# A change to a kernel

A Trainium2 kernel in raw Bass. Each change is traced through the code before it is run; then its result is given, and at the end why.

## The inputs

From the reference program:

~~~python
kernel_name = 'mk_gnn_preln_d4_gnn_r32_fa12d4'
~~~

The reference program's inputs, by name, type and shape:

~~~text
x: float32 [3125, 128]
src: int32 [100000]
dst: int32 [100000]
edge_attr_64: float32 [100000, 64]
edge_type_4: int32 [100000]
edge_weight: float32 [100000]
edge_weight1: float32 [100000, 1]
node_vec1: float32 [3125, 1]
L1_gnn_W: float32 [128, 128]
L1_gnn_att_src: float32 [8, 16]
L1_gnn_att_dst: float32 [8, 16]
L1_gnn_bias: float32 [128]
L2_gnn_W1: float32 [4, 128, 128]
L2_gnn_b1: float32 [128]
L2_gnn_W2: float32 [4, 128, 128]
L2_gnn_b2: float32 [128]
L2_gnn_W3: float32 [4, 128, 128]
L2_gnn_b3: float32 [128]
L3_gnn_Wq: float32 [128, 128]
L3_gnn_bq: float32 [128]
L3_gnn_Wk: float32 [128, 128]
L3_gnn_bk: float32 [128]
L3_gnn_Wv: float32 [128, 128]
L3_gnn_bv: float32 [128]
L3_gnn_We: float32 [64, 8]
L3_gnn_be: float32 [8]
L3_gnn_Wc1: float32 [1, 32]
L3_gnn_bc1: float32 [32]
L3_gnn_Wc2: float32 [32, 8]
L3_gnn_bc2: float32 [8]
L3_gnn_Wd1: float32 [1, 16]
L3_gnn_bd1: float32 [16]
L3_gnn_Wd2: float32 [16, 8]
L3_gnn_bd2: float32 [8]
L3_gnn_Wo: float32 [128, 128]
L3_gnn_bo: float32 [128]
L3_gnn_gamma: float32 [128]
L3_gnn_beta: float32 [128]
~~~

## The kernel

This version passes the check below. Parts that the changes do not touch are left out, as marked.

~~~python
import concourse.bass as bass
from concourse import mybir
from contextlib import ExitStack
F32 = mybir.dt.float32
I32 = mybir.dt.int32
BF16 = mybir.dt.bfloat16
ALU = mybir.AluOpType
ACT = mybir.ActivationFunctionType
AXX = mybir.AxisListType.X
P = 128
N = 3125
D = 128
W = -(-N // P)
NP = W * P
E = 100000
SB = 8
EC = -(-E // (P * 16)) * 16
TE = -(-E // P)
TILE_COLS = -(-TE // P) * P
# ... lines 20 to 22 left out
HEADS = 8
C = D // HEADS
# ... lines 25 to 28 left out
PSUM_BANK = 512
# ... lines 30 to 32 left out
T = TG * CH
SLOTS = T * P
L = TG * P
RS = 4
TYPES = 4
CAPS = (7, 3, 2, 2, 2, 2, 1, 1, 1, 1, 1, 1)
KD = len(CAPS)
S = sum(CAPS)
HT = -(-W * S // CH) * CH
TT = HT + T
BLOCK = TYPES * P
SHARES = 16
# ... lines 45 to 47 left out
THETA = (0.5, 0.3, 0.2, 0.1)
class Chain:
    def __init__(self, engine, sem):
        self.engine, self.sem, self.n = engine, sem, 0
    def __call__(self, instruction):
        instruction.then_inc(self.sem, 1)
        self.n += 1
        self.engine.wait_ge(self.sem, self.n)
class Core:
    def __init__(self, nc):
        self.nc, self.held, self.spent = nc, [], []
    def sb(self, ctx, name, shape, dt=F32):
        return ctx.enter_context(self.nc.sbuf_tensor(name, shape, dt))
    def sem(self, name):
        handle = self.nc.alloc_semaphore(name=name)
        self.held[-1].append(handle)
        return handle
# ... lines 65 to 74 left out
                def _(pool):
                    for handle in k.spent:
                        pool.sem_clear(handle)
# ... lines 78 to 81 left out
def in_one_block(k, *stages):
    with k.nc.Block() as block:
        engines = {"sync": block.sync, "gpsimd": block.gpsimd, "vector": block.vector,
                   "scalar": block.scalar, "tensor": block.tensor}
        for name in engines:
            bodies = [stage[name] for stage in stages if name in stage]
            if bodies:
                @engines[name]
                def _(engine):
                    for body in bodies:
                        body(engine)
def bc(ap, shape):
    return ap.to_broadcast(shape)
# ... lines 95 to 99 left out
def setup(k, io):
# ... lines 101 to 103 left out
    with nc.Block() as block:
        @block.sync
        def _(sp):
            full = N // P
            sp.wait_ge(s_v, 1)
            sp.dma_start(k.x[:, 0:full, :], rows_in(io["x"][0:full * P, :])).then_inc(s_load, 16)
            sp.dma_start(k.x[0:N - full * P, full, :], io["x"][full * P:N, :]).then_inc(s_load, 16)
            sp.wait_ge(s_load, 32)
        @block.gpsimd
        def _(pool):
            pool.iota(k.iota[:, :], [[1, P]], base=0, channel_multiplier=0,
                      allow_small_or_imprecise_dtypes=True).then_inc(s_io, 1)
            pool.iota(k.pid[:, :], [[1, 1]], base=0, channel_multiplier=1,
                      allow_small_or_imprecise_dtypes=True).then_inc(s_io, 1)
        @block.vector
        def _(v):
# ... lines 120 to 122 left out
            v.wait_ge(s_io, 2)
            v.tensor_scalar(k.ident[:, :], k.iota[:, :], k.pid[:, 0:1], None, ALU.is_equal).then_inc(s_id, 1)
            v.tensor_scalar(k.before[:, :], k.iota[:, :], k.pid[:, 0:1], None, ALU.is_gt).then_inc(s_id, 1)
            v.wait_ge(s_id, 2)
            v.tensor_copy(k.ident16[:, :], k.ident[:, :]).then_inc(s_id, 1)
# ... lines 128 to 134 stand in the diff
        stat = k.sb(ctx, f"{tag}_stat", [P, W, 6])
        root = k.sb(ctx, f"{tag}_root", [P, 2, W])
        s_v, s_var, s_std, s_ld = (k.sem(f"{tag}_{name}") for name in ("v", "var", "std", "loaded"))
        of = lambda n: stat[:, :, n]
        with nc.Block() as block:
            @block.vector
            def _(v):
                step = Chain(v, s_v)
                for w in range(W):
                    v.bn_stats(stat[:, w, :], src[:, w, :]).then_inc(s_v, 1)
# ... lines 145 to 153 left out
                step(v.reciprocal(root[:, 0, :], root[:, 1, :]))
                for w in range(W):
                    v.tensor_scalar(dst[:, w, :], src[:, w, :], stat[:, w, MEAN:MEAN + 1], root[:, 0, w:w + 1],
                                    ALU.subtract, ALU.mult).then_inc(s_v, 1)
                step.n += W
# ... lines 159 to 170 stand in the diff
                act.activation(root[:, 1, :], root[:, 0, :], ACT.Sqrt, bias=k.eps[:, 0:1],
                               scale=1.0 / D).then_inc(s_std, 1)
def load_by_edge(sp, tile, src, sem):
    full, some = 112, P - 1
    sp.dma_start(tile[0:full, :], src[0:full * EC].rearrange("(p e) -> p e", e=EC)).then_inc(sem, 16)
    sp.dma_start(tile[full:some, :], src[full * EC:some * EC].rearrange("(p e) -> p e", e=EC)).then_inc(sem, 16)
    sp.dma_start(tile[some:P, 0:E - some * EC], src[some * EC:E].rearrange("(p e) -> p e", p=1)).then_inc(sem, 16)
LOADS_BY_EDGE = 3
def load_tiles(sp, rows, src, sem):
    whole, more = TE // P * P, TE - 1
    sp.dma_start(rows[:, 0:TE // P, :], src[0:whole * P].rearrange("(c q e) -> q c e", q=P, e=P)).then_inc(sem, 16)
# ... lines 182 to 186 left out
def places(k, tag, ctx, key, buckets, pos, idle, whole_tiles, start=None, bank=0, ready=None, first=None, spread=None,
# ... lines 188 to 196 left out
    tiles = k.sb(ctx, f"{tag}_tiles", [P, buckets], I32)
# ... lines 198 to 205 left out
        step = Chain(v, s_v)
# ... lines 207 to 257 left out
    def tensor(pe):
        pe.wait_ge(s_count, buckets + 1)
        pe.matmul(k.ps[bank][:, 0:buckets], k.ones[:, :], count[:, :], start=True, stop=True)
        pe.matmul(k.ps[bank + 1][:, 0:buckets], k.before[:, :], count[:, :], start=True, stop=True)\
            .then_inc(s_sum, 1)
# ... lines 263 to 265 left out
    within, at = room[:, 0:EC], room[:, EC:2 * EC]
# ... lines 267 to 322 left out
    def tensor(pe):
        pe.wait_ge(s_diag, 1)
        pe.matmul(k.ps[6][:, 0:P], k.ones[:, :], diag[:, :], start=True, stop=True).then_inc(s_row, 1)
        pe.wait_ge(s_tail, W + 1)
        pe.wait_ge(s_link, 1)
        pe.matmul(k.ps[7][:, 0:W], diag[:, :], tail[:, :], start=True, stop=True).then_inc(s_base, 1)
    return {"ranks": ranks, "spread": spread, "tensor": tensor}
def send_edges(pool, s_out, rec, pos, table, base=0):
# ... lines 331 to 346 left out
    node, wgt, rows, rows1 = edges
# ... lines 348 to 350 left out
        dst = k.sb(ctx, "flag_dst", [P, EC])
        back = k.sb(ctx, "flag_back", [P, EC])
        steps_back = k.sb(ctx, "steps_back", [P, 1])
        s_z, s_dst, s_ld, s_cv, s_back, s_n = (k.sem("edge_pads_set"), k.sem("dst_loaded"), k.sem("edges_loaded"),
                                               k.sem("flag_v"), k.sem("steps_back_counted"),
                                               k.sem("steps_back_summed"))
        pads = slice(E - (P - 1) * EC, EC)
        last = P - 1
# ... lines 359 to 376 left out
        def tensor(pe):
            pe.wait_ge(s_back, 1)
            pe.matmul(k.ps[6][:, 0:1], k.ones[:, :], steps_back[:, 0:1], start=True, stop=True).then_inc(s_n, 1)
# ... lines 380 to 391 left out
            load_tiles(sp, rows[:, 1, :, :], io["dst"], s_ld)
            load_tiles(sp, rows[:, 0, :, :], io["src"], s_ld)
# ... lines 394 to 398 left out
    node, wgt, rows, rows1 = edges
# ... lines 400 to 403 left out
    sorted_i = [nc.dram_tensor(f"sorted_{name}", [P * EC], I32).ap() for name in ("src", "dst", "type")]
    sorted_f = [nc.dram_tensor(f"sorted_{name}", [P * EC], F32).ap() for name in ("weight", "weight1")]
    with ExitStack() as ctx:
        rec = k.sb(ctx, "sort_rec", [P, EC, F])
        dist = k.sb(ctx, "sort_dist", [P, EC])
# ... lines 409 to 411 left out
        tmp = k.sb(ctx, "sort_tmp", [P, EC], I32)
# ... lines 413 to 417 left out
        s_own, s_v, s_pos, s_list, s_back, s_kept, s_st, s_fin, s_z, s_w1 = (
            k.sem(f"sort_{name}") for name in ("own_made", "v", "places_made", "listed", "read_back", "kept",
                                               "stored", "reloaded", "dist_cleared", "dist_loaded"))
# ... lines 421 to 459 left out
        def tensor(pe):
            half["tensor"](pe)
            whole["tensor"](pe)
# ... lines 463 to 509 left out
    per = 2 * PAIRS * CHUNKS
# ... lines 511 to 516 left out
    s_z, s_w = k.sem("attr_cleared"), k.sem("attr_weights_loaded")
    s_at = [k.sem(f"attr_loaded{q}") for q in range(2)]
    s_tr, s_cp, s_mm, s_ev = (k.sem(f"attr_{name}") for name in ("transposed", "copied", "terms_done", "terms_kept"))
    s_st = [k.sem(f"attr_terms_stored{q}") for q in range(2)]
# ... lines 521 to 526 left out
    C7 = TILE_COLS // P
# ... lines 528 to 560 left out
    def tensor(pe, first, last):
        if first == 0:
            pe.wait_ge(s_w, 48)
            transposes(pe, 0)
        for c in range(first, last):
            if c + 1 < chunks:
                transposes(pe, c + 1)
            products(pe, c)
# ... lines 569 to 652 left out
        sp.nop(nofuse=True)
# ... lines 654 to 662 left out
    node, wgt, rows, rows1 = edges
# ... lines 664 to 666 left out
        tmp = k.sb(ctx, "src_tmp", [P, EC], I32)
# ... lines 668 to 691 left out
        s_hot, s_used, s_sum, s_row, s_back, s_crow, s_out = (
            k.sem(f"count_{name}") for name in ("hot", "used", "window_summed", "row_copied", "turned", "turn_kept",
                                                "stored"))
        s_sent = k.pool_dma_sems("src_sent")
        banks = [(b, b * PSUM_BANK, min(PSUM_BANK, NP - b * PSUM_BANK)) for b in range(-(-NP // PSUM_BANK))]
        B = len(banks)
        per = PSUM_BANK // P
        C7 = TILE_COLS // P
# ... lines 700 to 869 left out
        def sync(sp):
            attr["sync"](sp)
            sp.sem_inc(s_out, 16)
            with sp.Fori(0, W - KD) as b:
                sp.wait_ge(s_crow, (b + 2) * B)
                sp.nop(nofuse=True)
                sp.dma_start(k.counts[:, :, bass.ds(b * P + KD * P, P)].rearrange("w p d -> p w d"), crow[:, :, :])\
                    .then_inc(s_out, 16)
            sp.wait_ge(s_out, 16 * (W - KD) + 16)
# ... lines 879 to 886 left out
    def sync(sp):
        sp.wait_ge(s_p, 2)
        view = table.rearrange("(c p e) r -> c p e r", c=CH, e=TT // CH)
        for c in range(CH):
            sp.dma_start(view[c], pad[:, :, :]).then_inc(s_out, 16)
        sp.wait_ge(s_out, 16 * CH)
    return {"gpsimd": gpsimd, "sync": sync}
def dist_terms(k, io, ctx, dist):
    H1 = 16
    wd1 = k.sb(ctx, "wd1_all", [P, H1])
    bd1 = k.sb(ctx, "bd1_all", [P, H1])
    wd2 = k.sb(ctx, "wd2_all", [P, H1 * HEADS])
# ... lines 899 to 937 stand in the diff
    return ap.rearrange("p (g c) -> p g c", c=CH)
def visits(k, ctx, tiles):
    win = k.sb(ctx, "visit_window", [P, T])
    win_src = k.win_src
# ... lines 942 to 954 left out
    def vector(v):
        step = Chain(v, s_v)
# ... lines 957 to 962 left out
        for b in range(1, W):
            mask = past[:, b % 2, :]
# ... lines 965 to 987 left out
        loc = node[:, 0, :]
# ... lines 989 to 1004 left out
    tmp = k.sb(ctx, "last_tmp", [P, 3, W])
# ... lines 1006 to 1008 left out
        step = Chain(v, s_v)
# ... lines 1010 to 1030 left out
    def tensor(pe):
        pe.matmul(k.ps[7][:, 0:W], k.before[:, :], k.deg[:, :], start=True, stop=True)
        pe.matmul(k.ps[7][:, P:P + W], k.ones[:, :], k.deg[:, :], start=True, stop=True).then_inc(s_pe, 1)
    return {"vector": vector, "tensor": tensor}
def conservation(k, io, ctx):
    HC = 32
# ... lines 1037 to 1039 left out
    nv = k.sb(ctx, "cons_node_vec", [P, W, 1])
    hid = k.sb(ctx, "cons_hidden", [P, HC, W])
    s_z, s_ld, s_v, s_lin, s_sig = (k.sem("cons_cleared"), k.sem("cons_loaded"), k.sem("cons_v"),
# ... lines 1043 to 1045 left out
    loads = [(wc1[:, 0, :], flat("L3_gnn_Wc1")), (wc1[:, 1, :], io["L3_gnn_bc1"].partition_broadcast(P)),
             (wc2[:, :, :].rearrange("p a b -> p (a b)"), flat("L3_gnn_Wc2")),
             (bc2[:, :], io["L3_gnn_bc2"].partition_broadcast(P)),
             (nv[:, 0:full, :], rows_in(io["node_vec1"][0:full * P, :])),
             (nv[0:N - full * P, full, :], io["node_vec1"][full * P:N, :])]
    def sync(sp):
        sp.wait_ge(s_z, 1)
# ... lines 1053 to 1060 stand in the diff
        step(v.tensor_tensor(hid[:, :, :], bc(nv[:, :, 0].unsqueeze(1), wide), bc(wc1[:, 0, :].unsqueeze(2), wide),
                             ALU.mult))
        step(v.tensor_tensor(hid[:, :, :], hid[:, :, :], bc(wc1[:, 1, :].unsqueeze(2), wide), ALU.add))
        step(v.tensor_scalar(hid[:, :, :], hid[:, :, :], 0.0, None, ALU.max))
        step(v.tensor_copy(k.cons[:, :, :], bc(bc2[:, :].unsqueeze(2), [P, HEADS, W])))
        for j in range(HC):
            for hd in range(HEADS):
                if j > 0:
                    v.wait_ge(s_v, 4 + (j - 1) * HEADS + hd + 1)
                v.scalar_tensor_tensor(k.cons[:, hd, :], hid[:, j, :], wc2[:, j, hd:hd + 1], k.cons[:, hd, :],
                                       ALU.mult, ALU.add).then_inc(s_v, 1)
        v.wait_ge(s_v, 4 + HC * HEADS)
        v.nop(nofuse=True).then_inc(s_lin, 1)
    def scalar(act):
# ... lines 1075 to 1081 stand in the diff
    step(v.scalar_tensor_tensor(loc[:, 0:T], win[:, :], -float(P), buf[:, :, 1], ALU.mult, ALU.add))
    step(v.memset(loc[:, T:], -1.0))
    step(v.tensor_copy(extra[:, 0:T], buf[:, :, 2]))
    step(v.memset(extra[:, T:], 0.0))
    tile = win[0:1, :].rearrange("p (n g) -> p n g", g=G)
# ... lines 1087 to 1090 left out
@own_semaphores
def window_sums(k, tag, stream, shares, own_rows, sum_rows, own, sums, loads=(), stored=None, beside=None):
    steps = T // (R * G)
    with ExitStack() as ctx:
        zero = k.sb(ctx, f"{tag}_zero", [1, PSUM_BANK])
        hot = k.sb(ctx, f"{tag}_hot", [P, R, G, P])
        rows = k.sb(ctx, f"{tag}_rows", [P, R, G, D])
        s_z = k.sem(f"{tag}_zero_set")
        s_hot, s_used, s_row, s_msg = ([k.sem(f"{tag}_{name}{r}") for r in range(R)] for name in
                                       ("hot", "summed", "streamed", "messages"))
        s_node, s_ld = k.pool_dma_sems(f"{tag}_of_nodes", 1)[0], k.sem(f"{tag}_loads")
# ... lines 1102 to 1166 left out
class OwnRows:
    PARTS = 5
    def __init__(self, k, tag, loop, den, own, rows, bias):
        self.k, self.loop, self.den, self.own, self.rows, self.bias = k, loop, den, own, rows, bias
# ... lines 1171 to 1175 left out
        less, step = Chain(v, self.s_less), Chain(v, self.s_den)
# ... lines 1177 to 1187 left out
        k, U = self.k, W // self.PARTS
        at = slice(n * U, (n + 1) * U)
        mine = self.rows[:, at, :].rearrange("p w (h c) -> p w h c", c=C)
# ... lines 1191 to 1200 left out
def project(k, tag, src, weights, cols, keep, store=None):
    U = PSUM_BANK // P
# ... lines 1203 to 1206 left out
        s_tr, s_cp, s_mm, s_kept, s_out = (k.sem(f"{tag}_transposed"), k.sem(f"{tag}_copied"), k.sem(f"{tag}_product"),
                                           k.sem(f"{tag}_kept"), k.sem(f"{tag}_stored"))
        def scalar(act):
            for g, windows in enumerate(groups):
                act.wait_ge(s_tr, g + 1)
                if g >= 2:
                    act.wait_ge(s_mm, groups[g - 1][0])
                n = len(windows)
                act.copy(src_t[:, g % 2, 0:n, :], k.ps[g % 2][:, 0:n * P].rearrange("p (a b) -> p a b", b=P))\
                    .then_inc(s_cp, 1)
        def vector(v):
            for w in range(W):
                v.wait_ge(s_mm, w + 1)
                keep(v, w, k.ps[2 + w % K][:, 0:cols]).then_inc(s_kept, 1)
            v.wait_ge(s_kept, W)
# ... lines 1222 to 1238 left out
        def sync(sp):
            sent = []
            for windows in groups:
                sp.wait_ge(s_kept, windows[-1] + 1)
                for to, what in store(windows[0], windows[-1] + 1):
                    sp.dma_start(to, what).then_inc(s_out, 16)
                    sent.append(what)
            sp.wait_ge(s_out, 16 * len(sent))
# ... lines 1247 to 1251 left out
def vector_steps(k, tag, steps, loads=(), stores=()):
    nc = k.nc
    s_ld, s_v, s_st = k.sem(f"{tag}_loads"), k.sem(f"{tag}_v"), k.sem(f"{tag}_stores")
    done = {}
    with nc.Block() as block:
        @block.vector
        def _(v):
            step = Chain(v, s_v)
            if loads:
                v.wait_ge(s_ld, 16 * len(loads))
            if steps is not None:
                steps(v, step)
            done["n"] = step.n
        @block.sync
        def _(sp):
            for dst, src in loads:
                sp.dma_start(dst, src).then_inc(s_ld, 16)
            if stores and steps is not None:
                sp.wait_ge(s_v, done["n"])
            for dst, src in stores:
# ... lines 1272 to 1327 stand in the diff
        v.tensor_tensor(wall[:, :, 1:P], dst[:, :, 1:P], dst[:, :, 0:P - 1], ALU.not_equal).then_inc(s_wall, 1)
        v.tensor_tensor(wall[:, :, 0:1], dst[:, :, 0:1], last[:, :].unsqueeze(2), ALU.not_equal).then_inc(s_wall, 1)
        v.wait_ge(s_wall, 3)
        v.tensor_scalar(wall[:, :, :], wall[:, :, :], -BIG, None, ALU.mult).then_inc(s_wall, 1)
        for f in range(2):
            for c in range(C7):
                ins = v.tensor_scalar(mask[:, f, c, :], dst[:, c, :], end[:, f, c:c + 1], -BIG, ALU.not_equal, ALU.mult)
        ins.then_inc(s_wall, 1)
    def sync(sp):
        whole = T // P
        sp.wait_ge(s_wall, 5)
        for to, what in ((k.loc_rows, turned), (k.dst_rows, dst), (k.wall_rows, wall),
                         (k.end_rows[0], mask[:, 0, :, :]), (k.end_rows[1], mask[:, 1, :, :])):
            sp.dma_start(to[0:whole * P, :].rearrange("(c q) e -> q c e", q=P), what[:, 0:whole, :]).then_inc(s_st, 16)
# ... lines 1342 to 1348 stand in the diff
    def __init__(self, k, ctx, edge, wide):
        self.k, self.edge, self.wide = k, edge, wide
        self.first = [sum(CAPS[:b]) for b in range(KD + 1)]
        self.near = k.sb(ctx, "pair_staged", [P, 2, S, RS])
# ... lines 1353 to 1355 left out
        self.s_near, self.s_hot, self.s_used, self.s_kept = (
            k.sem(f"pair_{name}") for name in ("staged", "hot", "summed", "kept"))
        self.s_st = [k.sem(f"pair_stored{q}") for q in range(self.STORES)]
# ... lines 1359 to 1362 left out
    def bank(self, b):
# ... lines 1364 to 1375 left out
    def sums(self, pe, a, q, p):
# ... lines 1377 to 1400 left out
        sp.nop(nofuse=True)
# ... lines 1402 to 1412 left out
    at = 0
# ... lines 1414 to 1419 left out
def edge_rows(k, tag, table_src, cols_src, by_dst, cols_dst, consume, finish, turned, keep_rows=None, pick=None,
              picked=None, beside=None):
    steps = T // (R * G)
    AHEAD = R - 1
    with ExitStack() as ctx:
        a = k.sb(ctx, f"{tag}_by_src", [P, R, G, cols_src])
        st = k.sb(ctx, f"{tag}_st", [P, R, G], I32)
        loc = k.sb(ctx, f"{tag}_loc", [P, R, G * P], BF16)
# ... lines 1428 to 1430 left out
        s_st, s_loc, s_kept = ([k.sem(f"{tag}_{name}{r}") for r in range(R)] for name in ("staged", "loc_loaded", "kept"))
# ... lines 1432 to 1604 left out
    def __init__(self, k, tag, ctx, kept_from, top_from, mask=None):
        self.k, self.kept_from, self.top_from = k, kept_from, top_from
        self.wall = k.sb(ctx, f"{tag}_wall", [P, P + L + 1])
        self.top = k.sb(ctx, f"{tag}_top", [P, 1 + P + L])
        self.kept = k.sb(ctx, f"{tag}_kept", [P, P + L])
        self.mask = k.sb(ctx, f"{tag}_masks", [P, 2, L], BF16)[:, :, :] if mask is None else mask
        self.rows = k.sb(ctx, f"{tag}_rows", [1, 6, HEADS, CH])
# ... lines 1612 to 1633 left out
    def load(self, sp, i):
        rows = lambda table: table.rearrange("(c t) e -> t c e", c=CH)[bass.ds(i, 1), :, :]\
            .rearrange("a c e -> (a c) e").unsqueeze(1).to_broadcast([CH, HEADS, P])
        sp.wait_ge(self.s_wall, i * 16 + 16)
        sp.nop(nofuse=True)
        sp.dma_start(self.wall[:, bass.ds(i * P + P, P)], rows(self.k.wall_rows)).then_inc(self.s_wall, 16)
# ... lines 1640 to 1644 left out
        step = Chain(v, self.s_v)
# ... lines 1646 to 1652 left out
    def turn(self, pe, i, par):
        k = self.k
        pe.wait_ge(self.s_ready, i + 1)
        pe.wait_ge(self.s_kept, i + 1)
        pe.wait_ge(self.s_scan, i + 2)
        pe.nop(nofuse=True)
        pe.transpose(k.ps[6][:, 0:P], self.kept_from[:, 1 - par, :], k.ident[:, :])
        pe.transpose(k.ps[7][:, 0:P], self.top_from[:, (1 - par) % self.top_from.shape[1], :], k.ident[:, :]).then_inc(self.s_turned, 1)
# ... lines 1661 to 1672 left out
        step = Chain(v, self.s_carry)
        v.wait_ge(self.s_ends, 32)
        later, earlier = slice(1, CH), slice(0, CH - 1)
# ... lines 1676 to 1693 left out
        step = Chain(v, self.s_v)
        step.n = 3 + len({id(self.kept_from), id(self.top_from)})
# ... lines 1696 to 1702 left out
        both = lambda make: [make(f).then_inc(self.s_v, 1) for f in range(2)]
# ... lines 1704 to 1712 left out
        later, earlier = slice(1, CH), slice(0, CH - 1)
# ... lines 1714 to 1729 left out
        ins = v.tensor_copy(self.flat(VAL + f).rearrange("p (c h) -> p c h", h=HEADS),
                            self.rows[0:1, IN + f, :, :].rearrange("p h c -> p c h"))
# ... lines 1732 to 1734 left out
        self.k, self.turned, self.sums, self.to = k, turned, sums, Turned.PIECES
# ... lines 1736 to 1749 left out
        turned, step = self.turned, Chain(v, self.s_v)
# ... lines 1751 to 1759 left out
        rows = turned.rows
# ... lines 1761 to 1776 left out
        k, turned = self.k, self.turned
# ... lines 1778 to 1781 left out
class ToSlots:
    U = 3
    STEPS = TG // U
    def __init__(self, k, tag, src, dst, banks):
        self.k, self.src, self.dst, self.banks = k, src, dst.rearrange("p t h -> p (t h)"), banks
        self.s_tr, self.s_cp = k.sem(f"{tag}_turned_back"), k.sem(f"{tag}_by_slot")
    def turn(self, pe, n):
        U, PL = self.U, len(self.banks)
        if n >= PL:
            pe.wait_ge(self.s_cp, n - PL + 1)
        for u in range(U):
            ins = pe.transpose(self.k.ps[self.banks[n % PL]][:, u * P:(u + 1) * P],
                               self.src[:, (n * U + u) * P:(n * U + u + 1) * P], self.k.ident[:, :])
        ins.then_inc(self.s_tr, 1)
    def part(self, n):
        U = self.U
        return (self.dst[:, n * (U * P):(n + 1) * (U * P)], self.k.ps[self.banks[n % len(self.banks)]][:, 0:U * P])
    def take_by_scalar(self, act, n):
        act.wait_ge(self.s_tr, n + 1)
        act.copy(*self.part(n)).then_inc(self.s_cp, 1)
    def take_by_vector(self, v, n):
# ... lines 1803 to 1855 stand in the diff
    window = [b for b in range(KD) for _ in range(CAPS[b])]
    banks = [(c, c * PSUM_BANK, min(PSUM_BANK, COLS - c * PSUM_BANK)) for c in range(-(-COLS // PSUM_BANK))]
    B = len(banks)
    with ExitStack() as ctx:
        heavy = k.sb(ctx, "near_heavy", [P, W, S, RS])
        light = k.sb(ctx, "near_light", [P, T, RS])
        at = k.sb(ctx, "near_at", [P, 2, W, S], BF16)
        over = k.sb(ctx, "near_over", [P, 3, T])
        iota = k.sb(ctx, "near_iota", [P, P], BF16)
        wide = k.sb(ctx, "near_iota_wide", [P, NP], mybir.dt.float16)
# ... lines 1866 to 1871 left out
        s_ld, s_io, s_v, s_hot, s_used, s_over, s_oused, s_sum, s_row, s_add, s_deg = (
            k.sem(f"near_{name}") for name in ("list_loaded", "iota", "steps", "hot", "used", "over_hot", "over_used",
                                               "summed", "row_copied", "added", "degrees"))
        s_st = [k.sem(f"near_stored{q}") for q in range(2)]
# ... lines 1876 to 1973 left out
        def sync(sp):
# ... lines 1975 to 1979 left out
            def store(a, q, i):
                sp.wait_ge(s_row, a * B + 3 * B)
                sp.nop(nofuse=True)
                sp.dma_start(k.counts[bass.ds(a, 1), :, 0:COLS].rearrange("a p d -> (a p) d"), row[:, q, :])\
                    .then_inc(s_st[q], 16)
            over_src(sp, store)
            for q in range(2):
                sp.wait_ge(s_st[q], 16 * len(range(q, W, 2)) + 16)
# ... lines 1988 to 2040 stand in the diff
    wide = [P, W, D]
    SLOPE = 0.2
    AD = 2 * HEADS
    t_src = nc.dram_tensor("l1_by_src", [NP, D + HEADS], F32).ap()
    kept = nc.dram_tensor("l1_rows", [T // G, P, G, D], F32).ap()
    with ExitStack() as outer:
# ... lines 2047 to 2049 left out
        s_c = k.sem("l1_score_steps")
        turned = Turned(k, "l1_turned", outer, e, top)
        before = outer.enter_context(ExitStack())
        edge = k.sb(before, "pair_edges", [P, W * S, RS])
        pair_iota = k.sb(before, "pair_iota", [P, BLOCK])
        with ExitStack() as ctx:
# ... lines 2056 to 2059 left out
            loads = [(w[:, :], io["L1_gnn_W"]),
# ... lines 2061 to 2066 left out
            tmp = k.sb(ctx, "l1_tmp", [P, W, D])
# ... lines 2068 to 2078 left out
        slots = lambda ring, par, r: ring[:, par, r * G * HEADS:(r + 1) * G * HEADS].rearrange("p (g h) -> p g h", h=HEADS)
# ... lines 2080 to 2102 left out
                def vector(v):
                    shares.less(v)
                    shares.sum_up(v)
                    for n in range(ToSlots.STEPS):
                        to_den.take_by_vector(v, n)
                def scalar(act):
                    shares.exps(act)
                    for n in range(ToSlots.STEPS):
                        to_share.take_by_scalar(act, n)
                    for n in range(ToSlots.STEPS):
                        to_m.take_by_scalar(act, n)
# ... lines 2114 to 2123 left out
                def sync(sp):
                    sp.wait_ge(to_m.s_cp, ToSlots.STEPS)
                    sp.dma_start(rows_of(0), m).then_inc(s_st, 16)
                    sp.wait_ge(to_den.s_cp, ToSlots.STEPS)
                    sp.dma_start(rows_of(1), den).then_inc(s_st, 16)
# ... lines 2129 to 2144 left out
def layer_relational(k, io):
    nc = k.nc
    SLOPE = 0.01
    ROUNDS = 3
    U = PSUM_BANK // P
    RING = 6
    groups = [range(w, min(w + U, W)) for w in range(0, W, U)]
    STEPS = KD * len(groups)
    SUPERS = T // (R * G)
    slots = list(range(len(groups) - 1, STEPS - len(groups)))
    after = [slots[n * len(slots) // SHARES] for n in range(SHARES)]
    table = nc.dram_tensor("l2_table", [NP, TYPES * D], F32).ap()
# ... lines 2157 to 2235 left out
            def load(m):
                b, c = divmod(m % STEPS, len(groups))
                a0, a1 = groups[c][0], groups[c][-1] + 1
                if m >= RING:
                    sp.wait_ge(s_dense, m - RING + 1)
                sp.dma_start(ring[:, m % RING, 0:(a1 - a0) * BLOCK],
                             k.pairs[b, :, a0:a1, :].rearrange("p a c -> p (a c)")).then_inc(s_ld[m % RING], 16)
# ... lines 2243 to 2355 left out
def layer_attention(k, io, out):
    nc = k.nc
    t_q = nc.dram_tensor("l3_q", [NP, D], F32).ap()
    with ExitStack() as outer:
        t_h, t_x = (nc.dram_tensor(f"l3_{name}", [NP, D], F32).ap() for name in ("h", "x"))
# ... lines 2361 to 2447 left out
                def tensor(pe):
                    shares.ends_turned(pe)
                    pe.wait_ge(shares.s_sum, Turned.PIECES + 1)
                    for n in range(ToSlots.STEPS):
                        back.turn(pe, n)
                def sync(sp):
                    for a, b in zip(parts, parts[1:]):
                        sp.wait_ge(back.s_cp, b)
                        sp.dma_start(k.node_rows[1].rearrange("(p t) h -> p t h", p=P)[:, a * PART:b * PART, :],
                                     by_slot[:, a * PART:b * PART, :]).then_inc(s_st, 16)
                    for to, what in ((h, rows_in(t_h)), (x_rows, rows_in(t_x))):
                        sp.dma_start(to, what).then_inc(s_again, 16)
                    sp.wait_ge(s_again, 32)
# ... lines 2461 to 2576 left out
~~~

## The check

Each version is built for the chip and then run in the instruction-level simulator with its race detector on. The run must end, and the outputs must be finite and agree with the reference within bounds. A version can fail by a data race, a semaphore race, a deadlock, NaN or inf, wrong values, a read of memory that it has not written, or a refusal by the build. The simulator fills memory that was never written with NaN and refuses most reads of bytes that still belong to an earlier tile.

## Change 1, to the kernel above

~~~diff
--- before.py
+++ after.py
@@ -128,7 +128,7 @@
             v.wait_ge(s_id, 3)
             v.wait_ge(s_ones, 2)
 @own_semaphores
-def layernorm(k, tag, src, dst, relu=True, loads=()):
+def layernorm(k, tag, src, dst, relu=True, loads=(), ahead=None):
     nc = k.nc
     EVEN, ODD, MEAN, DIFF = 1, 4, 0, 3
     with ExitStack() as ctx:
@@ -159,12 +159,15 @@
                 v.wait_ge(s_v, step.n)
                 if relu:
                     step(v.tensor_scalar(dst[:, :, :], dst[:, :, :], 0.0, None, ALU.max))
-            if loads:
+            if loads or ahead is not None:
                 @block.sync
                 def _(sp):
+                    if ahead is not None:
+                        ahead(sp)
                     for to, what in loads:
                         sp.dma_start(to, what).then_inc(s_ld, 16)
-                    sp.wait_ge(s_ld, 16 * len(loads))
+                    if loads:
+                        sp.wait_ge(s_ld, 16 * len(loads))
             @block.scalar
             def _(act):
                 act.wait_ge(s_var, 1)
@@ -899,39 +902,40 @@
     bd2 = k.sb(ctx, "bd2_all", [P, HEADS])
     hid = k.sb(ctx, "dist_hidden", [P, 2, EC])
     dterm = k.sb(ctx, "dist_term", [P, HEADS, EC])
-    s_w, s_h, s_ac, s_st = (k.sem("dist_weights_loaded"), k.sem("hidden_ready"), k.sem("dist_steps"),
-                            k.sem("dist_stored"))
+    s_w, s_hid, s_ac, s_st = (k.sem("dist_weights_loaded"), k.sem("dist_hidden_made"), k.sem("dist_steps"),
+                              k.sem("dist_stored"))
     flat = lambda name: io[name].rearrange("a b -> (a b)").partition_broadcast(P)
     vec = lambda name: io[name].partition_broadcast(P)
     loads = [(wd1, flat("L3_gnn_Wd1")), (bd1, vec("L3_gnn_bd1")), (wd2, flat("L3_gnn_Wd2")), (bd2, vec("L3_gnn_bd2"))]
-    steps = HEADS * (H1 + 1)
+    def hidden(act, units):
+        for j in units:
+            if j == 0:
+                act.wait_ge(s_w, 16 * len(loads))
+            if j >= 2:
+                act.wait_ge(s_ac, HEADS * (j - 1))
+            act.activation(hid[:, j % 2, :], dist, ACT.Relu, bias=bd1[:, j:j + 1], scale=wd1[:, j:j + 1]).then_inc(s_hid, 1)
     def vector(v):
-        v.wait_ge(s_w, 16 * len(loads))
-        for h in range(HEADS):
-            v.tensor_copy(dterm[:, h, :], bc(bd2[:, h:h + 1], [P, EC])).then_inc(s_ac, 1)
-        done = HEADS
         for j in range(H1):
-            if j >= 2:
-                v.wait_ge(s_ac, HEADS * j)
-            v.tensor_scalar(hid[:, j % 2, :], dist, wd1[:, j:j + 1], bd1[:, j:j + 1],
-                            ALU.mult, ALU.add).then_inc(s_h, 1)
-            v.wait_ge(s_h, j * 2 + 1)
-            v.tensor_scalar(hid[:, j % 2, :], hid[:, j % 2, :], 0.0, None, ALU.max).then_inc(s_h, 1)
-            v.wait_ge(s_h, j * 2 + 2)
+            v.wait_ge(s_hid, j + 1)
             for h in range(HEADS):
-                v.wait_ge(s_ac, done - HEADS + 1)
-                v.scalar_tensor_tensor(dterm[:, h, :], hid[:, j % 2, :],
-                                       wd2[:, j * HEADS + h:j * HEADS + h + 1],
-                                       dterm[:, h, :], ALU.mult, ALU.add).then_inc(s_ac, 1)
-                done += 1
+                weight = wd2[:, j * HEADS + h:j * HEADS + h + 1]
+                if j == 0:
+                    ins = v.tensor_scalar(dterm[:, h, :], hid[:, 0, :], weight, bd2[:, h:h + 1], ALU.mult, ALU.add)
+                else:
+                    v.wait_ge(s_ac, (j - 1) * HEADS + h + 1)
+                    ins = v.scalar_tensor_tensor(dterm[:, h, :], hid[:, j % 2, :], weight, dterm[:, h, :],
+                                                 ALU.mult, ALU.add)
+                ins.then_inc(s_ac, 1)
     def load(sp):
         for to, what in loads:
             sp.dma_start(to[:, :], what).then_inc(s_w, 16)
     def store(sp):
-        sp.wait_ge(s_ac, steps)
+        sp.wait_ge(s_ac, HEADS * H1)
         sp.dma_start(k.dist_terms, dterm[:, :, :]).then_inc(s_st, 16)
+    def stored(sp):
         sp.wait_ge(s_st, 16)
-    return {"sync": load, "vector": vector}, {"sync": store}
+    return {"load": load, "vector": vector, "scalar": hidden, "store": store, "stored": stored, "units": H1,
+            "room": dterm[:, :, :].rearrange("p h e -> p (h e)"), "left": (s_st, 16)}
 def by_step(ap):
     return ap.rearrange("p (c g) -> p g c", c=CH)
 def in_loop_order(ap):
@@ -1053,8 +1057,9 @@
         with k.nc.allow_non_contiguous_dma(reason="one number for each node, once"):
             for dst, src in loads:
                 sp.dma_start(dst, src).then_inc(s_ld, 16)
+    def clear(v):
+        v.memset(nv[:, :, :], 0.0).then_inc(s_z, 1)
     def vector(v):
-        v.memset(nv[:, :, :], 0.0).then_inc(s_z, 1)
         v.wait_ge(s_ld, 16 * len(loads))
         step = Chain(v, s_v)
         wide = [P, HC, W]
@@ -1075,7 +1080,7 @@
         act.wait_ge(s_lin, 1)
         act.activation(k.cons[:, :, :], k.cons[:, :, :], ACT.Sigmoid).then_inc(s_sig, 1)
         act.wait_ge(s_sig, 1)
-    return {"sync": sync, "vector": vector, "scalar": scalar}
+    return {"sync": sync, "clear": clear, "vector": vector, "scalar": scalar}
 def list_steps(v, step, buf, index, loc, extra, win, win_i, packed):
     step(v.memset(index[:, T:], 0))
     step(v.tensor_copy(index[:, 0:T], buf[:, :, 0]))
@@ -1272,56 +1277,66 @@
                 sp.dma_start(dst, src).then_inc(s_st, 16)
             if stores:
                 sp.wait_ge(s_st, 16 * len(stores))
-def slot_rows(k, ctx):
+def slot_rows(k, ctx, room, left):
     C7 = -(-T // P)
     turned = k.sb(ctx, "loc_turned", [P, C7, P], BF16)
     beyond = k.sb(ctx, "loc_beyond", [R * G, P], BF16)
     dst = k.sb(ctx, "dst_turned", [P, C7, P])
     last = k.sb(ctx, "dst_tile_behind", [P, C7])
-    wall = k.sb(ctx, "walls_turned", [P, C7, P])
-    mask = k.sb(ctx, "end_masks_turned", [P, 2, C7, P], BF16)
-    chunk = k.sb(ctx, "chunk_ends", [P, 2, T])
+    chunk = room[:, 0:2 * T].rearrange("p (m t) -> p m t", m=2)
+    wall = room[:, 2 * T + C7 * P:2 * T + 2 * C7 * P].rearrange("p (c e) -> p c e", e=P)
+    mask = room[:, 2 * T:2 * T + C7 * P].bitcast(BF16).rearrange("p (m c e) -> p m c e", m=2, e=P)
     end = k.sb(ctx, "chunk_ends_by_tile", [P, 2, C7])
     s_tr, s_kept, s_set, s_wall, s_st = (k.sem(f"slots_{name}") for name in ("turned", "kept", "set", "walls", "stored"))
     per = PSUM_BANK // P
     wide = lambda c: min(P, T - c * P)
-    block = lambda bank, c, n: k.ps[bank + c // per][0:n, c % per * P:(c % per + 1) * P]
-    def tensor(pe):
-        pe.wait_ge(s_set, 6)
-        for bank, table in ((0, k.loc[:, 0:T]), (2, k.dst_f[:, 1:T + 1])):
-            for c in range(C7):
-                ins = pe.transpose(block(bank, c, wide(c)), table[:, c * P:c * P + wide(c)], k.ident[:, :])
-            ins.then_inc(s_tr, 1)
+    bank = k.ps[7]
+    batches = [(to, table, range(c, min(c + per, C7))) for to, table in ((turned, k.loc[:, 0:T]), (dst, k.dst_f[:, 1:T + 1]))
+               for c in range(0, C7, per)]
+    kept_by = [sum(len(cs) for _, _, cs in batches[:m]) for m in range(len(batches) + 1)]
+    ends_at = 2 * P
+    def turn(pe, m):
+        if m == 0:
+            pe.wait_ge(s_set, 6)
+        else:
+            pe.wait_ge(s_kept, kept_by[m])
+        _, table, cs = batches[m]
+        for n, c in enumerate(cs):
+            ins = pe.transpose(bank[0:wide(c), n * P:(n + 1) * P], table[:, c * P:c * P + wide(c)], k.ident[:, :])
+        ins.then_inc(s_tr, 1)
+    def turn_ends(pe):
+        pe.wait_ge(s_kept, kept_by[len(batches)])
+        col = lambda f, c: bank[0:wide(c), ends_at + f * C7 + c:ends_at + f * C7 + c + 1]
         for c in range(C7):
-            ins = pe.matmul(k.ps[4][0:wide(c), c:c + 1], k.dst_f[:, c * P:c * P + wide(c)], k.ident[:, P - 1:P],
-                            start=True, stop=True)
+            pe.matmul(col(0, c), k.dst_f[:, c * P:c * P + wide(c)], k.ident[:, P - 1:P], start=True, stop=True)
         for f, slot in ((0, 0), (1, P - 1)):
             for c in range(C7):
-                ins = pe.matmul(k.ps[4][0:wide(c), (1 + f) * C7 + c:(1 + f) * C7 + c + 1],
-                                chunk[:, f, c * P:c * P + wide(c)], k.ident[:, slot:slot + 1], start=True, stop=True)
+                ins = pe.matmul(col(1 + f, c), chunk[:, f, c * P:c * P + wide(c)], k.ident[:, slot:slot + 1],
+                                start=True, stop=True)
         ins.then_inc(s_tr, 1)
-        pe.wait_ge(s_kept, 2 * C7)
-        pe.wait_ge(s_wall, 1)
     def scalar(act):
-        for f, (bank, to) in enumerate(((0, turned), (2, dst))):
-            act.wait_ge(s_tr, f + 1)
-            for c in range(C7):
-                act.copy(to[0:wide(c), c, :], block(bank, c, wide(c))).then_inc(s_kept, 1)
-    def vector(v):
+        for m, (to, _, cs) in enumerate(batches):
+            act.wait_ge(s_tr, m + 1)
+            for n, c in enumerate(cs):
+                act.copy(to[0:wide(c), c, :], bank[0:wide(c), n * P:(n + 1) * P]).then_inc(s_kept, 1)
+    def ends_of_chunks(v):
         v.memset(beyond[:, :], -1.0).then_inc(s_set, 1)
         v.memset(dst[:, C7 - 1, :], -1.0).then_inc(s_set, 1)
         v.memset(last[:, C7 - 1:C7], -1.0).then_inc(s_set, 1)
         v.memset(end[:, :, C7 - 1:C7], -1.0).then_inc(s_set, 1)
         of_chunk = k.dst_f[:, 1:T + 1].rearrange("p (c g) -> p c g", c=CH)
+        v.wait_ge(*left)
         for f, g in ((0, 0), (1, TG - 1)):
             v.tensor_copy(chunk[:, f, :].rearrange("p (c g) -> p c g", c=CH),
                           bc(of_chunk[:, :, g:g + 1], [P, CH, TG])).then_inc(s_set, 1)
         v.wait_ge(s_set, 6)
-        v.wait_ge(s_tr, 3)
+    def walls(v):
+        v.wait_ge(s_tr, len(batches) + 1)
+        at = lambda f, c: bank[0:wide(c), ends_at + f * C7 + c:ends_at + f * C7 + c + 1]
         for c in range(C7):
-            v.tensor_copy(last[0:wide(c), c:c + 1], k.ps[4][0:wide(c), c:c + 1])
+            v.tensor_copy(last[0:wide(c), c:c + 1], at(0, c))
             for f in range(2):
-                ins = v.tensor_copy(end[0:wide(c), f, c:c + 1], k.ps[4][0:wide(c), (1 + f) * C7 + c:(1 + f) * C7 + c + 1])
+                ins = v.tensor_copy(end[0:wide(c), f, c:c + 1], at(1 + f, c))
         ins.then_inc(s_wall, 1)
         v.wait_ge(s_kept, 2 * C7)
         v.wait_ge(s_wall, 1)
@@ -1342,7 +1357,8 @@
             sp.dma_start(to[whole * P:T, :], what[0:T - whole * P, whole, :]).then_inc(s_st, 16)
         sp.dma_start(k.loc_rows[T:T + R * G, :], beyond[:, :]).then_inc(s_st, 16)
         sp.wait_ge(s_st, 16 * 11)
-    return {"tensor": tensor, "scalar": scalar, "vector": vector}, {"sync": sync}
+    return {"turn": turn, "batches": len(batches), "turn_ends": turn_ends, "scalar": scalar, "ends_of_chunks": ends_of_chunks,
+            "walls": walls, "sync": sync}
 class PairBlocks:
     STEPS, PARTS, RING, PLACES = 2, 2 * R, 4, 4
     STORES = KD // RING
@@ -1803,53 +1819,6 @@
         v.wait_ge(self.s_tr, n + 1)
         v.tensor_copy(*self.part(n)).then_inc(self.s_cp, 1)
 @own_semaphores
-def count_product(k, tag, rows, acc, before=(), after=()):
-    U = 4
-    with ExitStack() as ctx:
-        cnt = k.sb(ctx, f"{tag}_counts", [P, U, NP])
-        st = k.sb(ctx, f"{tag}_rows", [P, U, D])
-        sums = k.sb(ctx, f"{tag}_sums", [P, NP])
-        s_all, s_cp, s_tr, s_kept = (k.sem(f"{tag}_summed"), k.sem(f"{tag}_copied"), k.sem(f"{tag}_transposed"),
-                                     k.sem(f"{tag}_kept"))
-        s_ld, s_st, s_used = ([k.sem(f"{tag}_{name}{u}") for u in range(U)] for name in ("loaded", "staged", "used"))
-        banks = [(b, b * PSUM_BANK, min(PSUM_BANK, NP - b * PSUM_BANK)) for b in range(-(-NP // PSUM_BANK))]
-        per = PSUM_BANK // P
-        def sync(sp):
-            for w in range(W):
-                if w >= U:
-                    sp.wait_ge(s_used[w % U], w // U)
-                sp.dma_start(cnt[:, w % U, :], k.counts[w, :, :]).then_inc(s_ld[w % U], 16)
-        def scalar(act):
-            for w in range(W):
-                if w >= U:
-                    act.wait_ge(s_used[w % U], w // U)
-                act.copy(st[:, w % U, :], rows[:, w, :]).then_inc(s_st[w % U], 1)
-            act.wait_ge(s_all, 1)
-            for b, col, n in banks:
-                act.copy(sums[:, col:col + n], k.ps[b][:, 0:n]).then_inc(s_cp, 1)
-        def vector(v):
-            for b, col, n in banks:
-                v.wait_ge(s_tr, b + 1)
-                v.tensor_copy(acc[:, b * per:b * per + n // P, :],
-                              k.ps[b][:, 0:n].rearrange("p (w d) -> p w d", d=D)).then_inc(s_kept, 1)
-            v.wait_ge(s_kept, len(banks))
-        def tensor(pe):
-            for w in range(W):
-                u = w % U
-                pe.wait_ge(s_ld[u], (w // U + 1) * 16)
-                pe.wait_ge(s_st[u], w // U + 1)
-                for b, col, n in banks:
-                    ins = pe.matmul(k.ps[b][:, 0:n], st[:, u, :], cnt[:, u, col:col + n], start=w == 0,
-                                    stop=w == W - 1)
-                ins.then_inc(s_used[u] if w + 1 < W else s_all, 1)
-            for b, col, n in banks:
-                pe.wait_ge(s_cp, b + 1)
-                for w in range(n // P):
-                    ins = pe.transpose(k.ps[b][:, w * P:(w + 1) * P], sums[:, col + w * P:col + (w + 1) * P],
-                                       k.ident[:, :])
-                ins.then_inc(s_tr, 1)
-        in_one_block(k, *before, {"sync": sync, "scalar": scalar, "vector": vector, "tensor": tensor}, *after)
-@own_semaphores
 def near_counts(k):
     COLS, OVER = KD * P, 4
     first = [sum(CAPS[:b]) for b in range(KD + 1)]
@@ -1988,53 +1957,144 @@
         in_one_block(k, {"gpsimd": gpsimd, "vector": vector, "scalar": scalar, "tensor": tensor, "sync": sync})
 @own_semaphores
 def layer_filter(k, io, tiles, dist):
-    nc = k.nc
+    ROUNDS = len(THETA) - 1
+    U = 5
+    per = PSUM_BANK // P
+    banks = [range(w, min(w + per, W)) for w in range(0, W, per)]
+    ascending, descending = list(range(W)), list(range(W - 1, -1, -1))
+    of_src = [ascending, descending, ascending]
+    sum_order = [descending, ascending, ascending]
+    bank_order = [banks[::-1], banks, banks]
     with ExitStack() as ctx:
         h = k.sb(ctx, "l0_h", [P, W, D])
-        layernorm(k, "ln0", k.x, h)
-        scaled = k.sb(ctx, "l0_scaled", [P, W, D])
-        acc = k.sb(ctx, "l0_acc", [P, W, D])
-        tmp = k.sb(ctx, "l0_degree_tmp", [P, 4, W])
-        wide = [P, W, D]
-        s_c, s_s = k.sem("l0_clipped"), k.sem("l0_root")
-        s_n = k.sem("l0_deg_steps")
-        with nc.Block() as block:
-            @block.vector
-            def _(v):
-                v.tensor_scalar(tmp[:, 0, :], k.deg[:, :], 1.0, None, ALU.max).then_inc(s_c, 1)
-                v.wait_ge(s_s, 1)
-                step = Chain(v, s_n)
-                step(v.reciprocal(k.dinv[:, :], tmp[:, 1, :]))
-                step(v.tensor_scalar(k.no_edge[:, :], k.deg[:, :], 0.0, None, ALU.is_equal))
-                step(v.tensor_scalar(k.some_edge[:, :], k.deg[:, :], 0.0, None, ALU.is_gt))
-                step(v.tensor_tensor(k.dinv0[:, :], k.dinv[:, :], k.some_edge[:, :], ALU.mult))
-            @block.scalar
-            def _(act):
-                act.wait_ge(s_c, 1)
-                act.activation(tmp[:, 1, :], tmp[:, 0, :], ACT.Sqrt).then_inc(s_s, 1)
-        dinv = bc(k.dinv[:, :].unsqueeze(2), wide)
-        def first(v, step):
-            step(v.scalar_tensor_tensor(k.x[:, :, :], h[:, :, :], THETA[0], k.x[:, :, :], ALU.mult, ALU.add))
-            step(v.tensor_tensor(scaled[:, :, :], h[:, :, :], dinv, ALU.mult))
-        vector_steps(k, "l0_first", first)
-        for r in range(1, len(THETA)):
-            with ExitStack() as beside:
+        cnt = k.sb(ctx, "l0_counts", [P, U, NP])
+        scaled = k.sb(ctx, "l0_scaled", [P, 2, W, D])
+        tmp = k.sb(ctx, "l0_degree_tmp", [P, 2, W])
+        minus = k.sb(ctx, "l0_minus_dinv", [P, W])
+        s_clip, s_root, s_dinv, s_x, s_h, s_st, s_bank = (
+            k.sem(f"l0_{name}") for name in ("degrees_clipped", "degree_roots", "dinv_steps", "terms_added", "rows_updated",
+                                             "rows_scaled", "bank_summed"))
+        s_ld, s_used = ([k.sem(f"l0_counts_{name}{u}") for u in range(U)] for name in ("loaded", "used"))
+        terms = dist_terms(k, io, ctx, dist)
+        visit = visits(k, ctx, tiles)
+        slots = slot_rows(k, ctx, terms["room"], terms["left"])
+        rows_last = last_rows(k, ctx)
+        cons = conservation(k, io, ctx)
+        loads, uses, loaded, used = [], {}, [0] * U, [0] * U
+        held = [None] * U
+        for r in range(ROUNDS):
+            for n, w in enumerate(of_src[r]):
+                u = w % U
+                if held[u] != w:
+                    loads.append((r, w, used[u]))
+                    loaded[u] += 1
+                    held[u] = w
+                uses[r, w] = loaded[u]
+                if n + 1 < W:
+                    used[u] += 1
+        def load(sp, w, free):
+            if free:
+                sp.wait_ge(s_used[w % U], free)
+            sp.dma_start(cnt[:, w % U, :], k.counts[w, :, :]).then_inc(s_ld[w % U], 16)
+        def first_loads(sp):
+            for _, w, free in loads[:U]:
+                load(sp, w, free)
+            terms["load"](sp)
+        layernorm(k, "ln0", k.x, h, ahead=first_loads)
+        def sync(sp):
+            cons["sync"](sp)
+            for r in range(ROUNDS):
+                for n, (at, w, free) in enumerate(loads):
+                    if at == r and n >= U:
+                        load(sp, w, free)
                 if r == 1:
-                    before, after = dist_terms(k, io, beside, dist)
-                    count_product(k, f"l0_sum{r}", scaled, acc, [before], [after])
-                elif r == 2:
-                    count_product(k, f"l0_sum{r}", scaled, acc, [visits(k, beside, tiles)])
-                else:
-                    turned, stored = slot_rows(k, beside)
-                    count_product(k, f"l0_sum{r}", scaled, acc,
-                                  [turned, last_rows(k, beside), conservation(k, io, beside)], [stored])
-            def update(v, step):
-                step(v.tensor_tensor(acc[:, :, :], acc[:, :, :], dinv, ALU.mult))
-                step(v.tensor_tensor(h[:, :, :], h[:, :, :], acc[:, :, :], ALU.subtract))
-                step(v.scalar_tensor_tensor(k.x[:, :, :], h[:, :, :], THETA[r], k.x[:, :, :], ALU.mult, ALU.add))
-                if r + 1 < len(THETA):
-                    step(v.tensor_tensor(scaled[:, :, :], h[:, :, :], dinv, ALU.mult))
-            vector_steps(k, f"l0_update{r}", update)
+                    terms["store"](sp)
+            slots["sync"](sp)
+            terms["stored"](sp)
+        def scale(act, r, w):
+            act.activation(scaled[:, r % 2, w, :], h[:, w, :], ACT.Copy, scale=k.dinv[:, w:w + 1]).then_inc(s_st, 1)
+        def scalar(act):
+            act.wait_ge(s_clip, 1)
+            act.activation(tmp[:, 1, :], tmp[:, 0, :], ACT.Sqrt).then_inc(s_root, 1)
+            act.wait_ge(s_dinv, 1)
+            for w in of_src[0]:
+                scale(act, 0, w)
+                if w == 2:
+                    terms["scalar"](act, range(0, 2))
+            terms["scalar"](act, range(2, terms["units"]))
+            for r in range(1, ROUNDS):
+                for n, w in enumerate(w for bank in bank_order[r - 1] for w in bank):
+                    act.wait_ge(s_h, (r - 1) * W + n + 1)
+                    scale(act, r, w)
+            slots["scalar"](act)
+            cons["scalar"](act)
+        def update(v, r):
+            n = r * W
+            v.wait_ge(s_x, 1 + r * len(banks))
+            for p, bank in enumerate(bank_order[r]):
+                v.wait_ge(s_bank, r * len(banks) + p + 1)
+                for w in bank:
+                    v.scalar_tensor_tensor(h[:, w, :], k.psum[:, w * D:(w + 1) * D], minus[:, w:w + 1], h[:, w, :],
+                                           ALU.mult, ALU.add).then_inc(s_h, 1)
+                n += len(bank)
+                if r + 1 == ROUNDS:
+                    add_term(v, r, bank, n)
+            if r + 1 < ROUNDS:
+                for bank in banks:
+                    add_term(v, r, bank, n)
+        def add_term(v, r, bank, n):
+            mine = slice(bank[0], bank[-1] + 1)
+            v.wait_ge(s_h, n)
+            v.scalar_tensor_tensor(k.x[:, mine, :], h[:, mine, :], THETA[r + 1], k.x[:, mine, :], ALU.mult, ALU.add)\
+                .then_inc(s_x, 1)
+        def vector(v):
+            cons["clear"](v)
+            v.tensor_scalar(tmp[:, 0, :], k.deg[:, :], 1.0, None, ALU.max).then_inc(s_clip, 1)
+            v.wait_ge(s_root, 1)
+            step = Chain(v, s_dinv)
+            step(v.reciprocal(k.dinv[:, :], tmp[:, 1, :]))
+            step(v.tensor_scalar(minus[:, :], k.dinv[:, :], -1.0, None, ALU.mult))
+            step(v.tensor_scalar(k.no_edge[:, :], k.deg[:, :], 0.0, None, ALU.is_equal))
+            step(v.tensor_scalar(k.some_edge[:, :], k.deg[:, :], 0.0, None, ALU.is_gt))
+            step(v.tensor_tensor(k.dinv0[:, :], k.dinv[:, :], k.some_edge[:, :], ALU.mult))
+            v.scalar_tensor_tensor(k.x[:, :, :], h[:, :, :], THETA[0], k.x[:, :, :], ALU.mult, ALU.add).then_inc(s_x, 1)
+            terms["vector"](v)
+            update(v, 0)
+            visit["vector"](v)
+            update(v, 1)
+            slots["ends_of_chunks"](v)
+            cons["vector"](v)
+            slots["walls"](v)
+            rows_last["vector"](v)
+            update(v, 2)
+            v.wait_ge(s_x, 1 + ROUNDS * len(banks))
+        def tensor(pe):
+            for r in range(ROUNDS):
+                for n, w in enumerate(of_src[r]):
+                    u = w % U
+                    pe.wait_ge(s_ld[u], 16 * uses[r, w])
+                    staged = n if r == 0 else [w for bank in bank_order[r - 1] for w in bank].index(w)
+                    pe.wait_ge(s_st, r * W + staged + 1)
+                    mine = bank_order[r - 1] if n == 0 and r > 0 else bank_order[r]
+                    done = 0
+                    for p, bank in enumerate(mine):
+                        done += len(bank)
+                        if n == 0 and r > 0:
+                            pe.wait_ge(s_h, (r - 1) * W + done)
+                        for to in bank:
+                            ins = pe.matmul(k.psum[:, to * D:(to + 1) * D], cnt[:, u, to * P:(to + 1) * P],
+                                            scaled[:, r % 2, w, :], start=n == 0 and to == bank[0],
+                                            stop=n == W - 1 and to == bank[-1])
+                        if n == W - 1:
+                            ins.then_inc(s_bank, 1)
+                    if n < W - 1:
+                        ins.then_inc(s_used[u], 1)
+                    if r == ROUNDS - 1 and 4 <= n < 4 + 2 * slots["batches"] and n % 2 == 0:
+                        slots["turn"](pe, (n - 4) // 2)
+                    if r == ROUNDS - 1 and n == 4 + 2 * slots["batches"]:
+                        slots["turn_ends"](pe)
+                        rows_last["tensor"](pe)
+        in_one_block(k, {"sync": sync, "gpsimd": visit["gpsimd"], "scalar": scalar, "vector": vector, "tensor": tensor})
 @own_semaphores
 def layer_gat(k, io):
     nc = k.nc
~~~

### Trace

1. The diff, hunk by hunk.
- `layernorm` gains `ahead`, run on sync. The wait on `s_ld` is kept only under `if loads`.
- `dist_terms`: hidden units move to ScalarE (`s_hid`, `hid`, `dterm`, `s_ac`). The store is split from its wait, and `room` and `left` are exported.
- `conservation`: the memset of `nv` becomes `clear`.
- `slot_rows`: `chunk`, `wall` and `mask` live in `room`. All its PSUM work moves to bank 7 (`turn`, `turn_ends`, `walls`).
- `count_product` is removed.
- `layer_filter`: one block, `cnt` with 5 slots, `scaled` with 2, sums in `k.psum` banks 0 to 6, semaphores `s_st`, `s_h`, `s_x`, `s_bank`, `s_ld`, `s_used`.

2. `layernorm`. Can the early loads be lost? `first_loads` issues counts 0 to 4 with `free` 0, then the four weight DMAs. Their semaphores and tiles belong to `layer_filter`, which outlives the layernorm. PE later waits `s_ld[u]` at 16, and ScalarE waits `s_w` at 64. Closed.

3. Distance terms. W=25 and EC=784. Unit 0 waits `s_w`. Unit 2 reuses `hid` slot 0 and waits `s_ac` 8, the end of unit 0's eight readers. Unit 15 waits 112, the end of unit 13. The vector side waits `s_hid` j+1, and for j=1, h=0 it waits `s_ac` 1, the write of `dterm[:,0]`. The last value is 128 = `HEADS * H1`. For j=0, `mult` by the weight and `add` of `bd2` replaces the old seed. `wd2` and `bd2` are covered through ScalarE's wait on 64. Closed.

4. Count slots. Round 0 loads w=0..24; w=5 waits `s_used[0]` 1. The last use, w=24, gives no increment, so slot 4 stands at 4. Round 1 starts with w=24 still held, and its use brings slot 4 to 5. The load of w=19 waits exactly 5. Round 1 ends on w=0 without an increment. Round 2 holds 0 to 4, and w=5 waits for the increment that the round-2 use of w=0 gives. `uses` counts completed loads, one DMA in flight per semaphore. Closed.

5. The product. `cnt[:,u,to block]` is lhsT [source, destination] and `scaled` is [source, D], so the output is [destination, D], already in row form. With `minus`, h becomes h - dinv*sum, the old update. At n=0 `start` is set only on `bank[0]`: it clears the 2 KiB bank's bits, and the other three windows overwrite on clear bits, as the Trainium skill's PSUM page states. Bank 6 holds window 24 alone. Windows 4b to 4b+3 sit in bank b.

6. Do rounds collide? Round 0's `s_bank` rises per bank in the order 6,5,...,0, and the update waits p+1. PE's n=0 of round 1 waits `s_h` 1, then 5, ..., 25 before touching each bank. `staged` for w=24 is 0 and for w=23 is 4, matching ScalarE's order 24,20,21,22,23. Round 2 writes `scaled` slot 0 after `s_h` past 25, hence after round 1's sums and all round-0 reads. The adds to `k.x` reach 1+21, and every update begins by waiting `s_x`. Closed.

7. Room reuse. CH*HEADS fills the 128 partitions in `load`, so CH=16; T's exact value is left out. Seven tile columns would need 2T+1792 floats against 6272, which fits for a T up to 896. `v.wait_ge(*left)` waits 16 on the store of `dterm`, issued by sync after round 1's loads, and those depend only on PE. `mask` takes C7*P words as bf16 for two masks, and `wall` starts after it. Disjoint.

8. Turning in bank 7. With C7=7 there are four batches, at n=4,6,8,10 of round 2. Batch m waits `s_kept` at `kept_by[m]` (4, 7, 11), so ScalarE has left the bank. `turn_ends` at n=12 waits 14, then writes columns 256 to 276. Vector's `walls` waits `s_tr` 5. No cycle appears: `ends_of_chunks` precedes it and needs no PE turn.

9. What follows `turn_ends` on PE? `rows_last["tensor"](pe)` opens with `pe.matmul(k.ps[7][:, 0:W], ...)` and then writes `k.ps[7][:, P:P + W]`, with no wait. Meanwhile `walls` runs `v.tensor_copy(last[0:wide(c), c:c + 1], at(0, c))`, reading the same bank 7. Does something order them? `s_tr` 5 orders the ends before the reads, but both `rows_last` matmuls come after that increment. Nothing makes PE wait for `s_wall`, and vector does not wait for `s_pe` before `walls`.

10. The old stage ended its tensor body with `pe.wait_ge(s_wall, 1)`, and its ends were in bank 4, apart from bank 7. Both protections are gone. The columns differ (0-24 and 128-152 against 256-276), so values survive at byte level. However, the PSUM page of the Trainium skill says a TensorE write and a VectorE read in one bank and quadrant collide even at disjoint columns, and that guarding must be by bank. The partitions overlap from 0 up. Vector may arrive late because `cons["vector"]` is long, but no semaphore ensures that.

11. Remaining places. `cons["sync"]` waits `s_z`, given first by vector. The large tiles of the one block include `cnt` 64000 bytes, `scaled` 25600, `h` 12800, `dterm` 25088 and `hid` 6272; the total with global tiles cannot be formed. The definition of `k.psum` and the return of `visits` are left out.

12. Weighing: the counts, slots and accumulation close. The one open access pair is PE's `rows_last` matmuls against vector's reads in `walls`, both in bank 7, with the former `s_wall` wait removed. The forecast is a race report on that bank; a checker looking only at overlapping bytes would leave it unseen.

Verdict before the run: it fails with a data race (chance of passing: 35 in 100).

### Result

The version failed with a data race.

~~~text
PsumBankConflict: PSUM bank conflict (core 0): DVE READ(psum) and the earlier PE WRITE(psum) both use PSUM bank 7, partitions 0-31, and nothing orders them: the earlier instruction is PE instruction #5570 and engine DVE is only synchronized with PE instructions through #5568.
Prior Instruction I-17541 :  PE Matmult out=[dt.float32@psum_set+3712:[[4096, 128], [1, 25]]] in=[dt.float32@deg_set:[[25, 128], [1, 25]], dt.float32@ones_set:[[128, 128], [1, 128]]] start_tensor_calc=True stop_tensor_calc=True tile_size=(128, 128) tile_position=(0, 0)  update:S[last_degrees_summed]++1
Current Instruction I-15449 : DVE TensorCopy wait:S[slots_turned]>=5 out=[dt.float32@dst_tile_behind_set:[[7, 128], [1, 1]]] in=[dt.float32@psum_set+3840:[[4096, 128], [1, 1]]] 
~~~

## Trying a fix

Steps 9 and 10 found this: PE #5570 is the first `rows_last` matmul (psum+3712), while DVE's `walls` copy reads psum+3840, ordered only through PE #5568. PE must wait for `s_wall` 1 between `turn_ends` and `rows_last`, where the removed wait stood.

~~~diff
--- before.py
+++ after.py
@@ -1315,4 +1315,5 @@
                                 start=True, stop=True)
         ins.then_inc(s_tr, 1)
+        pe.wait_ge(s_wall, 1)
     def scalar(act):
         for m, (to, _, cs) in enumerate(batches):
~~~

The increment to `s_wall` 1 rides on the last bank 7 copy in `walls`, so both `rows_last` matmuls now follow every such read. The new risk is a deadlock, yet vector reaches `walls` needing only round 1's sums, the stored terms and the conservation loads, none of which needs later PE work. Left-out lines and whatever runs after this point, which the first fault may have hidden, keep some doubt. Chance of passing: 87 in 100.

The patched version passed the check.

The run confirms that the wait ends the conflict without deadlock; it was not run on a chip. The patch cures the fault. PE #5570 writes psum+3712, column 128, so it is the second `rows_last` matmul, not "the first". The forecast's "needing only" omits `s_root`, `s_hid` and left-out visit waits. Given up: round 2's sums after n=12 no longer overlap `cons["vector"]`. Waiting and running `rows_last` after n=24 would keep that, untested.

## Why change 1 failed

The deciding rule, in the message and on the PSUM page of the Trainium skill, guards by bank and quadrant, whatever the columns. Before the change the ends lay in bank 4, and the stage's tensor body ended by waiting for the copies out of it, so either protection would have been enough against the `rows_last` matmuls in bank 7.

That page says a TensorE write meeting a VectorE read there raises an error and mostly gives the reader wrong data. A chip would be harmed if the two overlapped in time (not run).

The trace in hindsight. The forecast was right, and steps 9 and 10 decided it. The message also settles step 10's doubt that VectorE "may arrive late" and step 12's about a checker of bytes only: order is judged, by bank.

Step 7 is false in "those depend only on PE". The loads wait on `s_used` from PE, but PE waits for `s_h` from VectorE and `s_st` from ScalarE. No cycle follows, because `update(v, 0)` precedes `ends_of_chunks`.

Step 6 goes too far in "hence after round 1's sums". `s_h` past 25 follows only the sums of the first bank that round 1 finishes; PE may still be summing the others. Slot 0 of `scaled` is still safe, because round 1's sums read slot 1 and all round-0 reads are over.

Step 7 took CH=16 and seven tile columns with their definitions left out. The message's 7-wide `dst_tile_behind` confirms the seven. Step 11's space total stayed open; the failing version's build reached the simulator, and the patched version passed.

To carry over. When a change moves PSUM work into a bank another stage uses, or removes a wait at the end of a stage, list every access to that bank by another engine that shares a 32-partition quadrant with the moved work. Check that semaphores order each such pair one way or the other, even where the columns differ. Here the VectorE reads had to come either before the `rows_last` matmuls or after them.
